# A change to a kernel

A Trainium2 kernel in raw Bass. Each change is traced through the code before it is run; then its result is given, and at the end why.

## The inputs

From the reference program:

~~~python
kernel_name = 'mk_lm_tower_d2_tok_ids512_r4_9d9d85'
~~~

The reference program's inputs, by name, type and shape:

~~~text
x: int32 [8, 256]
L0_tok_embed: float32 [8000, 128]
L0_tok_Wq: float32 [4, 128, 128]
L0_tok_bq: float32 [4, 128]
L0_tok_Wk: float32 [4, 128, 128]
L0_tok_bk: float32 [4, 128]
L0_tok_Wv: float32 [4, 128, 128]
L0_tok_bv: float32 [4, 128]
L0_tok_Wo: float32 [4, 128, 128]
L0_tok_bo: float32 [4, 128]
L0_tok_W1: float32 [4, 128, 512]
L0_tok_b1: float32 [4, 512]
L0_tok_W2: float32 [4, 512, 128]
L0_tok_b2: float32 [4, 128]
L0_tok_g1: float32 [4, 128]
L0_tok_be1: float32 [4, 128]
L0_tok_g2: float32 [4, 128]
L0_tok_be2: float32 [4, 128]
L0_tok_gf: float32 [128]
L0_tok_bf: float32 [128]
L0_attn_norm_gamma: float32 [128]
L0_attn_norm_beta: float32 [128]
L0_attn_w_qkv: float32 [128, 48]
L0_attn_w_out: float32 [16, 128]
L0_attn_b_out: float32 [128]
L0_attn_w_conv: float32 [1, 1, 33, 1]
L0_ffn_pin_w: float32 [256, 128]
L0_ffn_pin_b: float32 [128]
L0_ffn_router_w: float32 [128, 8]
L0_ffn_router_b: float32 [8]
L0_ffn_w1: float32 [8, 128, 512]
L0_ffn_b1: float32 [8, 512]
L0_ffn_w2: float32 [8, 512, 128]
L0_ffn_b2: float32 [8, 128]
L0_ffn_pout_w: float32 [128, 256]
L0_ffn_pout_b: float32 [256]
L0_ffn_ln_g: float32 [128]
L0_ffn_ln_b: float32 [128]
L1_attn_Wq: float32 [8, 128, 128]
L1_attn_bq: float32 [8, 128]
L1_attn_Wk: float32 [8, 128, 128]
L1_attn_bk: float32 [8, 128]
L1_attn_Wv: float32 [8, 128, 128]
L1_attn_bv: float32 [8, 128]
L1_attn_Wo: float32 [1024, 128]
L1_ffn_r_w1: float32 [128, 32]
L1_ffn_r_b1: float32 [32]
L1_ffn_r_w2: float32 [32, 3]
L1_ffn_r_b2: float32 [3]
L1_ffn_wq0: float32 [128, 128]
L1_ffn_wk0: float32 [128, 128]
L1_ffn_wv0: float32 [128, 128]
L1_ffn_wo0: float32 [128, 128]
L1_ffn_wq1: float32 [128, 128]
L1_ffn_wk1: float32 [128, 64]
L1_ffn_wv1: float32 [128, 64]
L1_ffn_wo1: float32 [128, 128]
L1_ffn_wq2: float32 [128, 128]
L1_ffn_wk2: float32 [128, 16]
L1_ffn_wv2: float32 [128, 16]
L1_ffn_wo2: float32 [128, 128]
~~~

## The kernel

This version passes the check below. Parts that the changes do not touch are left out, as marked.

~~~python
from contextlib import ExitStack
import concourse.bass as bass
from concourse import mybir
class Names:
    pass
F32 = mybir.dt.float32
BF16 = mybir.dt.bfloat16
I32 = mybir.dt.int32
ACT = mybir.ActivationFunctionType
ALU = mybir.AluOpType
AX = mybir.AxisListType
P = 128
B, S, D = 8, 256, 128
TOK = B * S
TILES = TOK // P
PAIRS = B // 2
PW = 2 * S
H, DK = 8, 16
# ... lines 19 to 29 left out
        self.eng, self.sem, self.n = eng, sem, 0
# ... lines 31 to 48 left out
PINV_ITERS = 6
# ... lines 50 to 57 left out
    order = [("F", 0), ("F", 1), ("F", 2), ("VT",), ("H", 0), ("F", 3), ("VO",), ("H", 1), ("N", 0), ("NT", 0), ("H", 2), ("N", 1),
             ("QK", 0), ("NT", 1), ("VW", 0), ("H", 3), ("NR", 0), ("NR", 1), ("NR", 2), ("N", 2), ("QK", 1), ("NT", 2), ("L", 0), ("N", 3), ("VW", 1),
             ("S2", 0), ("QK", 2), ("NT", 3), ("L", 1), ("M2", 0), ("E2", 0), ("QK", 3),
             ("A2", 0), ("S2", 1), ("L", 2), ("M2", 1), ("AT", 0), ("E2", 1), ("S31", 0), ("S2", 2), ("L", 3),
             ("A2", 1), ("M2", 2), ("E2", 2), ("S31", 1), ("S2", 3), ("M31", 0), ("E31", 0), ("AT", 1), ("M2", 3), ("E2", 3),
             ("A2", 2), ("AT", 2), ("S31", 2), ("M31", 1), ("A2", 3), ("AT", 3), ("E31", 1), ("M31", 2), ("SC",), ("NR", 3), ("ET", 0), ("S31", 3),
# ... lines 64 to 74 left out
def mixer_places(order):
    bank, before, last, used = {}, {}, {}, {}
# ... lines 77 to 87 left out
        bank[item], before[item] = i, last.get(i)
        last[i], used[i] = item, n
    return bank, before
def token_mixer(nc, m, t, f, sem, settle, banks, stack):
    def sb(name, shape, dt=F32):
        return stack.enter_context(nc.sbuf_tensor(name, shape, dt))
    rows, cols, wqkv = sb("mx_rows", [P, 3, D]), sb("mx_cols", [P, 2]), sb("mx_wqkv", [P, 3 * DK])
    wqk = sb("mx_wqk", [P, KROW + DK])
    wout, wvT, vo = sb("mx_wout", [DK, D]), sb("mx_wvT", [DK, P]), sb("mx_vo", [P, D])
    T, X = sb("mx_T", [P, PAIRS, 4, D]), m.X
# ... lines 98 to 115 left out
    order = mixer_order()
    place, before = mixer_places(order)
# ... lines 118 to 126 left out
        kind, g = key[0], key[-1]
# ... lines 128 to 130 left out
            return sem["vo_copied"], 2
# ... lines 132 to 138 left out
    with nc.Block() as block:
# ... lines 140 to 175 left out
                    pe.wait_ge(sem["vo_copied"], 1)
# ... lines 177 to 185 left out
                    pe.wait_ge(sem["xT_ready"], g + 1)
# ... lines 187 to 191 left out
                    pe.wait_ge(sem["vo_copied"], 2)
# ... lines 193 to 263 left out
                    product("B", hf, a, a).then_inc(sem["b_ready"], 1)
                    if it == 0:
                        pe.wait_ge(sem["scaled"], 2)
# ... lines 267 to 309 left out
        def _(act):
            for item in order:
# ... lines 312 to 314 left out
                    act.activation(wvT[:, :], bank_of(("VO",))[0:DK, 0:P], ACT.Copy).then_inc(sem["vo_copied"], 1)
                elif kind == "VO":
                    act.wait_ge(sem["vo_turned"], 2)
                    act.activation(vo[:, :], bank_of(item)[:, P:2 * P], ACT.Copy).then_inc(sem["vo_copied"], 1)
                elif kind == "F":
                    act.wait_ge(sem["f_rstd"], g + 1)
                    for i in range(4):
                        ins = act.activation(T[:, g, i], m.R[:, 4 * g + i, :], ACT.Identity,
                                             scale=frs[:, g, i:i + 1], bias=fnb[:, g, i:i + 1])
                    ins.then_inc(sem["f_xhat"], 1)
                elif kind == "N":
                    act.wait_ge(sem["x_rstd"], g + 1)
                    act.wait_ge(sem["h_ready"], g + 1)
                    for i in range(4):
                        ins = act.activation(T[:, g, i], m.R[:, 4 * g + i, :], ACT.Identity,
                                             scale=xrs[:, g, 1, i:i + 1], bias=xnb[:, g, 1, i:i + 1])
# ... lines 331 to 336 left out
                                   ).then_inc(sem["xT_ready"], 1)
# ... lines 338 to 349 left out
                elif kind == "E31":
# ... lines 351 to 353 left out
                    for i in range(4):
                        ins = act.activation(e1[:, g, i // 2, i % 2, :], bank[:, S + i * LM:S + (i + 1) * LM], ACT.Exp,
                                             bias=nmax[:, g, 1 + i:2 + i], accum_out=sums[:, g, 2 + i:3 + i])
# ... lines 357 to 360 left out
                elif kind == "ET":
# ... lines 362 to 366 left out
                    act.activation(e1T[:, g].rearrange("p k n -> p (k n)"), bank[:, 2 * P:4 * P], ACT.Copy).then_inc(sem["e_copied"], 1)
# ... lines 368 to 380 left out
                elif kind == "B":
                    _, it, hf = item
                    act.wait_ge(sem["g_ready"], 2 * it + hf + 1)
                    act.activation(gg[:, half[hf], :], pinv_bank("G", hf), ACT.Copy).then_inc(sem["g_copied"], 1)
# ... lines 385 to 389 left out
                elif kind == "X":
                    act.wait_ge(sem["r_rstd"], g + 1)
                    for i in range(4):
                        ins = act.activation(X[:, 4 * g + i, :], m.R[:, 4 * g + i, :], ACT.Identity,
                                             scale=frs[:, g, i:i + 1], bias=fnb[:, g, i:i + 1])
# ... lines 395 to 404 left out
                elif kind == "HN":
                    act.wait_ge(sem["h_psum"], PAIRS + 1)
                    act.activation(f.hT[:, MT_:MTOK], bank_of(item)[:, 0:B], ACT.Identity, bias=pinb[:, 0:1]).then_inc(sem["hT_ready"], 1)
        @block.vector
        def _(dve):
# ... lines 410 to 418 left out
            def inner(it, hf, kind):
# ... lines 420 to 427 left out
                    dve.scalar_tensor_tensor(out=d[:, h, :], in0=pinv_bank("B", hf), scalar=-0.25, in1=a7[:, h, :], op0=ALU.mult, op1=ALU.add
                                             ).then_inc(sem["d_ready"], 1)
                else:
                    last = it == PINV_ITERS - 1
                    for i, (name, zz) in enumerate((("ZT", zT),) if last else (("Z", z), ("ZT", zT))):
                        dve.wait_ge(sem["zz_ready"], 4 * it + hf + 1 if last else 2 * n + i + 1)
                        dve.scalar_tensor_tensor(out=zz[:, h, :], in0=zz[:, h, :], scalar=3.25, in1=pinv_bank(name, hf),
                                                 op0=ALU.mult, op1=ALU.add).then_inc(sem["z_ready"], 1)
            for item in order:
# ... lines 437 to 446 left out
                elif kind == "H":
# ... lines 448 to 451 left out
                    dve.tensor_tensor(pairof(m.R, g), T[:, g], bc4(rows[:, 1, :]), ALU.add).then_inc(sem["h_ready"], 1)
# ... lines 453 to 491 left out
                elif kind == "Z0":
# ... lines 493 to 500 left out
                    for src, dst in ((a2T, z), (a2, zT)):
                        dve.tensor_scalar(dst[:, :, :], src[:, :, :], allmax[:, 3:4], None, ALU.mult).then_inc(sem["scaled"], 1)
# ... lines 503 to 561 left out
                    pool.tensor_tensor(fnb[:, g, :], fnb[:, g, :], frs[:, g, :], ALU.mult).then_inc(sem["r_rstd"], 1)
                elif kind == "X":
                    pool.wait_ge(sem["x_ready"], g + 1)
                    pool.tensor_tensor(pairof(m.R, g), pairof(m.R, g), pairof(X, g), ALU.add)
# ... lines 566 to 571 stand in the diff
        return stack.enter_context(nc.sbuf_tensor(name, shape, dt))
    f = Names()
    f.hT, f.rw = sb("hT", [P, MTILES * P]), sb("rw", [P, EXPERTS])
    f.rb, f.b2 = sb("rb", [P, 2, EXPERTS]), sb("b2", [EXPERTS, P])
# ... lines 576 to 587 left out
    f.padded = ((f.inv8[0:B, :, :], t.all["inv8"]), (f.inv8[B:B + 2, :, :], t.all["ramp"].unsqueeze(1).broadcast_to([2, B, S])),
# ... lines 589 to 592 left out
UNITS = 12
THIRDS_LAST = (2, 0, 1)
PAIR_AT = (3, 0, 1, 2)
# ... lines 596 to 603 stand in the diff
    hT, rw, rb, b2, w1, w2, b1 = f.hT, f.rw, f.rb, f.b2, f.w1, f.w2, f.b1
    lg, oh1, oh2, key = (sb(n, [P, MTILES, EXPERTS]) for n in ("lg", "oh1", "oh2", "key"))
    gates = sb("gates", [P, EXPERTS, MTILES])
# ... lines 607 to 617 left out
    order = back_order()
# ... lines 619 to 622 left out
    def tile_at(n):
        return B if n == 0 else 2 * PAIR_AT[(n - 1) // 2] + (n - 1) % 2
    def turned(n):
        return banks[:, (0, 1, 7)[n % 3], 0:2 * P]
    def turned_out(eng, n):
# ... lines 628 to 633 stand in the diff
    def one(e):
        return slice(e, e + 1)
    def route(dve):
        chain = Link(dve, sem["dve_chain"])
        wide = lambda x: x.unsqueeze(2).broadcast_to([P, MTILES, EXPERTS])
        every = lambda x: x.unsqueeze(1).broadcast_to([P, MTILES, EXPERTS])
        dve.memset(accT[:, MTOK:], 0.0)
        dve.wait_ge(sem["logits_ready"], 1)
        chain.step(dve.tensor_tensor(lg[:, :, :], banks[:, 7, 0:MTILES * EXPERTS].rearrange("p (i e) -> p i e", e=EXPERTS),
# ... lines 643 to 662 left out
    with nc.Block() as block:
        @block.sync
        def _(sp):
# ... lines 666 to 677 left out
            def gates_of(e):
                if e >= 2:
                    sp.wait_ge(gates_load[e % 2], 16 * (e // 2))
                sp.dma_start(every_gate[:, e, :], rows[e:e + 1, :].broadcast_to([P, MTOK])).then_inc(gates_load[e % 2], 16)
# ... lines 682 to 697 left out
            for dst, src in m.loads_ahead:
                sp.dma_start(dst, src).then_inc(sem["loaded_ahead"], 16)
# ... lines 700 to 704 left out
            sp.wait_ge(sem["loaded_ahead"], 16 * len(m.loads_ahead))
        @block.tensor
        def _(pe):
# ... lines 708 to 748 left out
            for kind, i in order:
# ... lines 750 to 759 left out
                elif kind == "IV":
                    b = tile_at(i + 1)
                    turned_out(pe, i + 1)
                    for kt in range(2):
                        c = ((i % 2) * 2 + kt) * P
                        o = banks[:, 2 + i // 2, c:c + P]
                        for r in range(2):
# ... lines 767 to 772 stand in the diff
                        pe.wait_ge(sem["xT_ready"], i - 1)
                    for k in range(4):
                        ins = pe.transpose(banks[:, 6 + i % 2, k * P:(k + 1) * P], m.T[:, 4 * PAIR_AT[i] + k, :], m.ident[:, :])
                    ins.then_inc(sem["lin_ready0"], 1)
        @block.scalar
        def _(act):
            for e in range(EXPERTS):
# ... lines 780 to 784 left out
                for c in range(4):
                    for k in range(3):
# ... lines 787 to 796 left out
                        act.activation(hid[:, j, c, third(k)], banks[:, n % 4, 0:THIRD], ACT.Gelu,
                                       bias=b1[:, j, c:c + 1]).then_inc(sem["hid_ready"], 1)
            for kind, i in order:
                if kind == "DN":
                    k = THIRDS_LAST[i]
                    act.wait_ge(sem["down_ready"], 3 * (EXPERTS - 1) + i + 1)
                    act.activation(accT[:, third(k)], banks[:, 4 + k, 0:THIRD], ACT.Copy).then_inc(sem["acc_copied"], 1)
                elif kind == "OF" and i >= OF_DVE:
                    act.wait_ge(sem["of_ready"], i + 1)
                    act.activation(*copy_out(i), ACT.Copy).then_inc(sem["of_act"], 1)
                elif kind == "XH":
                    act.wait_ge(sem["g_rstd"], i + 1)
                    for k in range(4):
                        ins = act.activation(m.X[:, 4 * PAIR_AT[i] + k, :], banks[:, 2 + i, k * P:(k + 1) * P], ACT.Identity,
                                             scale=rs[:, 0, i, k:k + 1], bias=nb[:, 0, i, k:k + 1])
                    ins.then_inc(sem["ot_copied"], 1)
                elif kind == "T":
                    act.wait_ge(sem["rstd_ready"], i + 1)
                    for k in range(4):
# ... lines 816 to 821 stand in the diff
                    act.activation(m.xT[:, g * PW:(g + 1) * PW], banks[:, 6 + i % 2, :], ACT.Copy).then_inc(sem["xT_ready"], 1)
        @block.vector
        def _(dve):
# ... lines 825 to 841 left out
            for kind, i in order:
# ... lines 843 to 845 left out
                elif kind == "SG":
                    dve.wait_ge(sem["ot_ready"], 2 * i + 2)
                    statistics(0, i, lambda k: banks[:, 2 + i, k * P:(k + 1) * P]).then_inc(sem["g_stats"], 1)
                elif kind == "AF":
                    g = PAIR_AT[i]
                    dve.wait_ge(sem["ot_copied"], i + 1)
                    dve.wait_ge(sem["bias_added"], g + 1)
# ... lines 853 to 858 stand in the diff
            pool.wait_ge(sem["loaded"], 16 * len(m.loads))
            for i in range(PAIRS):
                pool.tensor_tensor(pairof(m.R, i), pairof(m.R, i), bc4(beta), ALU.add).then_inc(sem["bias_added"], 1)
            for kind, i in order:
                if kind in ("SG", "AF"):
# ... lines 864 to 885 left out
WH = 8
WIDE_STEPS = ("WT", "VO", "P", "SC", "T", "AV")
HEAD_LOADS = 4
def head_loads(t, m, j, head):
    return ((m.l1_wqk[:, j], t.all["l1_qk"][head].rearrange("a p i n -> (a p) i n")),
            (m.l1_cols[:, j, :], t.all["l1_cols"][head].rearrange("a p i -> (a p) i")),
            (m.l1_wvT[:, j], t.all["l1_vT"][head].rearrange("a p n -> (a p) n")),
            (m.l1_wo[:, j], t.all["l1_o"][head].rearrange("a p n -> (a p) n")))
def wide_order():
# ... lines 895 to 902 stand in the diff
        if h + 1 < WH:
            if b < 2:
# ... lines 905 to 927 stand in the diff
    scale = float(D) ** -0.5
    units, order, act_order, dve_order = wide_order()
    uses = [x for x in order if x[0] in ("WT", "VO", "P")]
    turn = {key: (n % 2, n // 2) for n, key in enumerate(uses)}
    at_turn = {v: k for k, v in turn.items()}
# ... lines 933 to 943 stand in the diff
        eng.wait_ge(sem["turned_act"] if n % 2 else sem["turned_dve"], n // 2 + 1)
    def head_loaded(eng, h):
        if h >= 2:
            eng.wait_ge(sem["heads_loaded0"] if h % 2 == 0 else sem["heads_loaded1"], 16 * HEAD_LOADS * (h // 2))
    with nc.Block() as block:
# ... lines 949 to 955 stand in the diff
                sp.dma_start(dst, src).then_inc(sem["loaded_ahead"], 16)
            chosen.sync_options(sp)
            for step, g in LAST_HEAD["sync"]:
                chosen.sync(sp, step, g)
            chosen.sync_end(sp)
            sp.wait_ge(sem["loaded_ahead"], 16 * len(last_loads))
            sp.wait_ge(sem["heads_loaded0"], 16 * HEAD_LOADS * (WH // 2 - 1))
            sp.wait_ge(sem["heads_loaded1"], 16 * HEAD_LOADS * (WH // 2 - 1))
# ... lines 964 to 970 left out
        def _(pe):
# ... lines 972 to 978 left out
            for item in order:
                if item[0] == "WT":
# ... lines 981 to 983 left out
                    for i in range(2):
                        ins = pe.transpose(bank[:, i * D:(i + 1) * D], wqk[:, h % 2, i, :], m.ident[:, :])
                    filled(item, ins)
                elif item[0] == "VO":
# ... lines 988 to 996 stand in the diff
                    pe.matmul(bank[:, 258:386], bv_wide[:, j, :], wo[:, j, :], start=True, stop=True)
                    filled(item, pe.matmul(bank[:, 386:387], bq_wide[:, j, :], scaled[:, j, 1:2], start=True, stop=True))
                elif item[0] == "P":
# ... lines 1000 to 1007 stand in the diff
                        for a in range(2):
                            c = g * PW + (2 * i + a) * P
                            ins = pe.matmul(bank[:, a * (D + 1):(a + 1) * (D + 1)], m.xT[:, c:c + P], vo[:, j, :],
                                            start=True, stop=True)
                    filled(item, ins)
# ... lines 1013 to 1019 stand in the diff
                        c = b * S + qt * P
                        ins = pe.matmul(sc[:, n % 3, qt * S:(qt + 1) * S], tq[:, h % 2, c:c + P], m.xT[:, b * S:(b + 1) * S],
                                        start=True, stop=True)
                    ins.then_inc(sem["sc_ready"], 1)
                elif item[0] == "T":
                    n = item[1]
                    pe.wait_ge(sem["exp_ready"], n + 1)
                    if n:
                        turned_out(pe, n - 1)
                    for kt in range(2):
                        for qt in range(2):
                            c = kt * S + qt * P
                            ins = pe.transpose(tr[:, c:c + P], probs[:, n % 4, qt, kt * P:(kt + 1) * P], m.ident[:, :])
                    ins.then_inc(sem["turned_ready"], 1)
                elif item[0] == "AV":
# ... lines 1035 to 1041 stand in the diff
                        for kt in range(2):
                            ins = pe.matmul(av[:, n % 2, qt * D:(qt + 1) * D], pT[:, n % 2, kt, qt * P:(qt + 1) * P],
                                            vp[:, h % 2, 2 * b + kt, 0:D], start=(kt == 0), stop=(kt == 1))
                    ins.then_inc(sem["av_ready"], 1)
                else:
                    chosen.tensor(pe, *item)
        @block.scalar
        def _(act):
            for item in act_order:
                if item[0] == "WT":
# ... lines 1052 to 1059 stand in the diff
                    ready(act, item)
                    act.activation(wT[:, j].rearrange("p i n -> p (i n)"), lin[:, turn[item][0], 0:2 * D], ACT.Copy
                                   ).then_inc(sem["weights_turned"], 1)
                elif item[0] == "VO":
# ... lines 1064 to 1070 stand in the diff
                    act.activation(vo[:, j, :], bank[:, 129:258], ACT.Copy)
# ... lines 1072 to 1079 stand in the diff
                    act.activation(tq[:, h % 2, g * PW:(g + 1) * PW], lin[:, turn[item][0], :], ACT.Identity,
                                   scale=scale, bias=both[:, h % 2, D:D + 1]).then_inc(sem["q_ready"], 1)
                elif item[0] == "SC":
                    n = item[1]
# ... lines 1084 to 1087 left out
                    for qt in range(2):
                        ins = act.activation(probs[:, n % 4, qt, :], sc[:, n % 3, qt * S:(qt + 1) * S], ACT.Exp,
                                             bias=shift[:, n % 3, qt:qt + 1], accum_out=sums[:, n % 4, qt:qt + 1])
# ... lines 1091 to 1093 left out
                elif item[0] == "T" and item[1] % 2:
# ... lines 1095 to 1098 left out
                    act.activation(pT[:, n % 2].rearrange("p k q -> p (k q)"), tr[:, :], ACT.Copy
                                   ).then_inc(sem["turned_act"], 1)
        @block.vector
        def _(dve):
            chain, c_chain = Link(dve, sem["dve_chain"]), Link(dve, sem["g_dve"])
            for item in dve_order:
# ... lines 1105 to 1111 stand in the diff
                    dve.tensor_tensor(vp[:, h % 2, k:k + 2, :], lin[:, turn[item][0], 0:2 * (D + 1)].rearrange("p (a n) -> p a n", a=2),
                                      bvo[:, h % 2, :].unsqueeze(1).broadcast_to([P, 2, D + 1]), ALU.add).then_inc(sem["v_ready"], 1)
                elif item[0] == "SC":
                    n = item[1]
                    h, b = units[n]
                    dve.wait_ge(sem["sc_ready"], n + 1)
                    if n >= 3:
# ... lines 1119 to 1125 stand in the diff
                    for qt in range(2):
                        of_row = vp[:, h % 2, 2 * b + qt, D:D + 1]
                        ins = dve.scalar_tensor_tensor(out=shift[:, n % 3, qt:qt + 1], in0=nmax[:, n % 3, qt:qt + 1], scalar=of_row,
# ... lines 1129 to 1132 left out
                elif item[0] == "T" and item[1] % 2 == 0:
# ... lines 1134 to 1235 left out
def route_memory(nc, t, stack):
    r = Names()
    def sb(name, shape, dt=F32):
        return stack.enter_context(nc.sbuf_tensor(name, shape, dt))
# ... lines 1240 to 1243 left out
    r.logits, r.key, r.top = sb("r_lg", [P, 2, OPTIONS]), sb("r_key", [P, 2, OPTIONS]), sb("r_top", [P, 2, 2])
    r.base, r.row, r.share = sb("r_base", [P, 1]), sb("r_row", [P, 2]), sb("r_share", [P, 1])
    r.index = sb("r_index", [P, B], I32)
# ... lines 1247 to 1252 left out
def chosen_attention(nc, m, r, sem, banks, stack, prefix, out):
    def sb(name, shape, dt=F32):
        return stack.enter_context(nc.sbuf_tensor(prefix + name, shape, dt))
# ... lines 1256 to 1275 left out
    def ready(eng, step, g):
        if (step, g) in turn:
            bank, i = turn[(step, g)]
            eng.wait_ge(lin_sem[bank], i + 1)
# ... lines 1280 to 1286 left out
    def sync(sp, step, g):
# ... lines 1288 to 1291 left out
        elif step in ("lq", "lk"):
# ... lines 1293 to 1300 left out
        elif step in ("x0", "x1"):
            b = int(step[1])
            sp.wait_ge(sem["g_mrow_sb"], 2 * g + b + 1)
            sp.dma_start(packed[MROW:TROW, 0, g % G_SLOTS, :, b * S:(b + 1) * S],
                         mT[0:3 * H, b, :].unsqueeze(1).broadcast_to([3 * H, H, S])).then_inc(mrow[b], 16)
        elif step in ("so0", "so1"):
# ... lines 1307 to 1309 left out
    def sync_options(sp):
        rows = r.options.rearrange("(p o) n -> p o n", o=OPTIONS)
        sp.wait_ge(sem["loaded_ahead"], 16 * len(r.loads))
# ... lines 1313 to 1321 left out
    def constants(pool, chain):
# ... lines 1323 to 1330 left out
        pool.wait_ge(sem["loaded_ahead"], 16 * len(r.loads))
# ... lines 1332 to 1336 left out
    def tensor(pe, step, g):
        def use():
            bank, i = turn[(step, g)]
# ... lines 1340 to 1347 stand in the diff
        if step == "nT":
            pe.wait_ge(sem["g_norm"], g + 1)
            bank = use()
            for i in range(4):
                ins = pe.transpose(bank[:, i * P:(i + 1) * P], m.X[:, 4 * g + i, :], m.ident[:, :])
# ... lines 1353 to 1371 left out
        elif step in ("Aq", "Ak"):
# ... lines 1373 to 1387 left out
        elif step[0] == "M" and step[1] != "T":
# ... lines 1389 to 1394 left out
            else:
                pe.wait_ge(sem["exp_ready"], B * WH)
# ... lines 1397 to 1401 left out
        elif step in ("MT0", "MT1"):
# ... lines 1403 to 1408 left out
        elif step[0] == "S":
# ... lines 1410 to 1416 left out
            else:
                pe.wait_ge(sem["added"], B * WH)
# ... lines 1419 to 1423 left out
        elif step[0:2] == "AV":
# ... lines 1425 to 1428 left out
            if j == 0:
# ... lines 1430 to 1432 left out
                else:
                    pe.wait_ge(sem["turned_dve"], B * WH // 2)
                    pe.wait_ge(sem["turned_act"], B * WH // 2)
# ... lines 1436 to 1439 left out
        elif step in ("T10", "T11"):
# ... lines 1441 to 1448 left out
        elif step in ("T20", "T21"):
# ... lines 1450 to 1455 left out
        elif step in ("C10", "C11"):
# ... lines 1457 to 1463 left out
    def scalar(act, step, g):
        if step == "nc":
            ready(act, "nT", g)
            act.activation(m.xT[:, g * PW:(g + 1) * PW], lin[turn[("nT", g)][0]], ACT.Copy).then_inc(sem["g_xT"], 1)
        elif step == "mc":
            ready(act, "mm", g)
            act.activation(r.mean[:, g, :], lin[turn[("mm", g)][0]][:, 0:2], ACT.Copy).then_inc(sem["g_mean_sb"], 1)
        elif step == "rr":
# ... lines 1472 to 1474 left out
            act.activation(r.hidden[:, g % 2], lin[turn[("mm", g)][0]][0:RH, 8:10].unsqueeze(2).broadcast_to([RH, 2, P]), ACT.Relu,
                           bias=r.b1[:, 0:1]).then_inc(sem["g_hidden_sb"], 1)
        elif step in ("pq", "pk"):
# ... lines 1478 to 1481 left out
            act.activation(parts[:, k, g % 2, 0 if k else 2], lin[turn[("Ak" if k else "Aq", g)][0]], ACT.Copy).then_inc(sem["g_first"], 1)
        elif step in ("yq", "yk"):
            k = int(step == "yk")
            act.wait_ge(sem["g_rest"], 2 * g + k + 1)
            act.activation(parts[:, k, g % 2, 1], rest[:, k], ACT.Copy).then_inc(sem["g_second"], 1)
        elif step == "Vc":
# ... lines 1488 to 1490 left out
            act.activation(v[:, 4 * (g % 2):4 * (g % 2) + 4, :, 0:DK].rearrange("p a h d -> p (a h) d"),
                           lin[turn[("V", g)][0]].rearrange("p (a d) -> p a d", d=DK), ACT.Copy).then_inc(sem["g_v"], 1)
        elif step in ("mt0", "mt1"):
# ... lines 1494 to 1497 left out
            act.activation(mT[0:3 * H, b, :], lin[turn[("MT%d" % b, g)][0]].bitcast(BF16)[0:3 * H, 0:S], ACT.Copy).then_inc(sem["g_mrow_sb"], 1)
# ... lines 1499 to 1504 left out
        elif step in ("O0", "O1"):
# ... lines 1506 to 1508 left out
            act.activation(osb[:, b, :], obank, ACT.Copy).then_inc(sem["g_o"], 1)
        elif step in ("t20", "t21"):
# ... lines 1511 to 1513 left out
            act.activation(oT[:, g % 2, b * S:(b + 1) * S], lin[turn[("T2%d" % b, g)][0]][:, 0:S], ACT.Copy).then_inc(sem["g_oT"], 1)
    def vector(dve, chain, step, g):
        if step == "nd":
            dve.wait_ge(sem["added"], B * (WH - 1) + 2 * g + 2)
# ... lines 1518 to 1526 left out
        elif step == "rd":
# ... lines 1528 to 1540 left out
            dve.tensor_copy(r.index[:, 2 * g:2 * g + 2], r.row[:, :]).then_inc(sem["g_index"], 1)
            dve.wait_ge(sem["g_index"], g + 1)
        elif step in ("rq", "rk"):
# ... lines 1544 to 1557 left out
        elif step in ("TR0", "TR1"):
# ... lines 1559 to 1563 left out
            dve.tensor_tensor(otok[:, b].rearrange("p q (h d) -> p (q h) d", h=H), src[:, :, 0:DK],
                              recip[:, b].unsqueeze(2).broadcast_to([P, 2 * H, DK]), ALU.mult).then_inc(sem["g_otok"], 1)
        elif step in ("C1d0", "C1d1"):
# ... lines 1567 to 1589 left out
        elif step in ("zq", "zk"):
# ... lines 1591 to 1593 left out
        elif step in ("Mp0", "Mp1"):
# ... lines 1595 to 1608 left out
def counters(nc, stack, stages):
# ... lines 1610 to 1613 left out
    made = [stack.enter_context(nc.semaphore("signal%d" % i)) for i in range(max(place.values()) + 1)]
    first, last = made[0].num, made[-1].num
# ... lines 1616 to 1621 left out
def build(nc, t, out):
    with ExitStack() as stack:
        def sb(name, shape, dt=F32):
            return stack.enter_context(nc.sbuf_tensor(name, shape, dt))
# ... lines 1626 to 1628 left out
        sem = dict(s)
# ... lines 1630 to 1638 left out
        m.loads, m.loads_ahead = [], []
        m.ident, m.identb, m.mhalf = sb("ident", [P, P]), sb("identb", [P, P], BF16), sb("mhalf", [P, 4])
        m.R, m.xT = sb("R", [P, TILES, D]), sb("xT", [P, TOK])
        m.rows = sb("rows", [P, 3, D])
        banks = stack.enter_context(nc.psum_tensor("banks", [P, 8, PW], F32))
        m.norm_scratch = (sb("n_stats", [P, 4, 6]), sb("n_mv", [P, 3, 4, 2]), sb("n_vareps", [P, 3, 4]), sb("n_rstd", [P, 3, 4]),
                          sb("n_nmean", [P, 3, 4]))
        m.bank = [banks[:, 0, :], banks[:, 1, :]]
        sb("spare", [P, 56])
        with ExitStack() as small:
            tok_transformer(nc, m, t, sem, settle, banks, small)
        m.T, m.X = sb("T", [P, TILES, D]), sb("X", [P, TILES, D])
# ... lines 1651 to 1656 stand in the diff
            f = expert_memory(nc, t, experts)
            with ExitStack() as small:
                token_mixer(nc, m, t, f, sem, settle, banks, small)
            with ExitStack() as small:
                frequency_experts(nc, m, t, f, sem, settle, banks, small)
        route = route_memory(nc, t, stack)
        sb("g_spare", [P, 120])
        chosen = chosen_attention(nc, m, route, sem, banks, stack, "g_", out)
        wide_attention(nc, m, t, sem, banks, stack, route.loads, chosen)
        settle()
def packed_memory(nc, stack, prefix):
    return stack.enter_context(nc.sbuf_tensor(prefix + "packed", [P, 2, PAIRS, H, PW], BF16))
def attention_memory(nc, m, banks, stack, prefix):
    def sb(name, shape, dt=F32):
        return stack.enter_context(nc.sbuf_tensor(prefix + name, shape, dt))
# ... lines 1672 to 1689 left out
LAYER_PAIRS = LAYERS * PAIRS
# ... lines 1691 to 1725 left out
def places_of(engine):
    rows = [(STARTS[g] + at, step, g) for step, at in PLACES[engine] for g in range(LAYER_PAIRS)]
    last = LAYER_PAIRS - PAIRS
    return [(step, g) for _, step, g in sorted(rows) if (g < last or step not in ("C5", "C5c")) and (g < PAIRS or step not in START_STEPS)
            and (g >= 2 or step != "GA")]
def token_layers(nc, block, m, t, sem, banks, stack):
    def sb(name, shape, dt=F32):
        return stack.enter_context(nc.sbuf_tensor(name, shape, dt))
# ... lines 1734 to 1738 left out
    order = {engine: places_of(engine) for engine in PLACES}
# ... lines 1740 to 1761 left out
    def lin_ready(eng, step, g):
        if (step, g) in turn:
            bank, i = turn[(step, g)]
            eng.wait_ge(sem["lin_ready"][bank], i + 1)
    def read_out(step, g):
# ... lines 1767 to 1777 left out
        if step == "C5":
            return sem["xT_ready"], PAIRS + g + 1
        return sem[{"V": "v_ready", "C2": "x1T_ready", "XT": "xT_ready"}[step]], g + 1
    @block.sync
    def _(sp):
# ... lines 1783 to 1791 left out
        for step, g in order["sync"]:
            if step == "W":
                layer = layer_of(g) + 1
                if g % PAIRS == 0 and layer < LAYERS:
                    if layer >= 2:
                        for name, loads in w.loads(t, layer - 1):
                            sp.wait_ge(sem[name], 16 * (layer - 1) * len(loads))
                        sp.wait_ge(sem["xT_ready"], PAIRS * layer)
# ... lines 1800 to 1809 left out
            elif step in ("x0", "x1"):
                b = int(step[1])
                sp.wait_ge(sem["mrow_sb"], mrow_at[(b, g)] + 1)
                sp.dma_start(m.packed[MROW:TROW, 0, g % PAIRS, :, b * S:(b + 1) * S],
                             m.mT[0:3 * H, b, :].unsqueeze(1).broadcast_to([3 * H, H, S])).then_inc(sem["mrow"][b], 16)
# ... lines 1815 to 1821 left out
    def _(pe):
# ... lines 1823 to 1829 left out
        for step, g in order["pe"]:
# ... lines 1831 to 1837 left out
            elif step in ("Aq", "Ak", "V"):
                pe.wait_ge(sem["xT_ready"], g + 1)
# ... lines 1840 to 1870 left out
            elif step[0] == "S":
# ... lines 1872 to 1878 left out
                for i in range(2):
                    h = 4 * hq + 2 * hp + i
                    scores = m.sbank[:, n % 2, i * S:(i + 1) * S]
# ... lines 1882 to 1890 left out
                    pe.wait_ge(sem["v_ready"], g + 1)
# ... lines 1892 to 1945 left out
    def _(act):
        for step, g in order["scalar"]:
# ... lines 1948 to 1951 left out
            elif step in ("pq", "pk"):
# ... lines 1953 to 1956 left out
                act.activation(m.parts[:, k, g % 2, 0 if k else 2], lin[turn[("Ak" if k else "Aq", g)][0]], ACT.Identity,
                               bias=w.qk_bias(l, k)).then_inc(sem["q_ready"], 1)
# ... lines 1959 to 2010 left out
                               ).then_inc(sem["xT_ready"], 1)
# ... lines 2012 to 2026 left out
                dve.wait_ge(sem["q_ready"], first_at[(k, g)] + 1)
# ... lines 2028 to 2040 left out
                ins.then_inc(sem["v_ready"], 1)
# ... lines 2042 to 2157 left out
def tok_transformer(nc, m, t, sem, settle, banks, stack):
    def sb(name, shape, dt=F32):
        return stack.enter_context(nc.sbuf_tensor(name, shape, dt))
# ... lines 2161 to 2316 left out
    t.ids, t.ident, t.positions, t.embed = aps["ids"], aps["ident"], aps["positions"], aps["L0_tok_embed"]
# ... lines 2318 to 2323 left out
~~~

## The check

Each version is built for the chip and then run in the instruction-level simulator with its race detector on. The run must end, and the outputs must be finite and agree with the reference within bounds. A version can fail by a data race, a semaphore race, a deadlock, NaN or inf, wrong values, a read of memory that it has not written, or a refusal by the build. The simulator fills memory that was never written with NaN and refuses most reads of bytes that still belong to an earlier tile.

## Change 1, to the kernel above

~~~diff
--- before.py
+++ after.py
@@ -566,6 +566,7 @@
     settle()
 MOE_SEMS = ("logits_ready chosen weights_exp gates_ready gates_turned gates_copied "
             "rows_stored gates_load0 gates_load1 up_loaded w2_loaded up_ready hid_ready gated down_ready acc_copied of_ready of_dve of_act ot_ready ot_copied g_stats g_rstd "
+            "head_rows head_turned head_vo head_ready0 head_ready1 head_ready2 head_ready3 head_q head_v "
             "dve_chain pool_chain act_chain").split()
 def expert_memory(nc, t, stack):
     def sb(name, shape, dt=F32):
@@ -596,8 +597,9 @@
 OF_DVE = 4
 def back_order():
     return [("DN", 0), ("DN", 1), ("OF", 0), ("OF", 1), ("OF", 2), ("DN", 2), ("OF", 3), ("IV", 0), ("OF", 4), ("IV", 1), ("OF", 5), ("OF", 6), ("SG", 0),
-            ("IV", 2), ("IV", 3), ("OF", 7), ("OF", 8), ("XH", 0), ("SG", 1), ("IV", 4), ("IV", 5), ("AF", 0), ("XH", 1), ("SG", 2), ("T", 0), ("IV", 6), ("IV", 7),
-            ("AF", 1), ("XH", 2), ("TR", 0), ("SG", 3), ("T", 1), ("AF", 2), ("XH", 3), ("TR", 1), ("T", 2), ("AF", 3), ("TR", 2), ("T", 3), ("TR", 3)]
+            ("IV", 2), ("IV", 3), ("OF", 7), ("OF", 8), ("WT", 0), ("XH", 0), ("SG", 1), ("IV", 4), ("IV", 5), ("AF", 0), ("VO", 0), ("XH", 1), ("SG", 2), ("T", 0), ("IV", 6), ("IV", 7),
+            ("AF", 1), ("XH", 2), ("TR", 0), ("SG", 3), ("T", 1), ("AF", 2), ("XH", 3), ("Pt", 0), ("P0", 0), ("P1", 0), ("TR", 1), ("T", 2),
+            ("Pt", 1), ("AF", 3), ("P0", 1), ("P1", 1), ("TR", 2), ("Pt", 2), ("P0", 2), ("P1", 2), ("T", 3), ("TR", 3)]
 def frequency_experts(nc, m, t, f, sem, settle, banks, stack):
     def sb(name, shape, dt=F32):
         return stack.enter_context(nc.sbuf_tensor(name, shape, dt))
@@ -628,6 +630,29 @@
         eng.wait_ge(*((sem["of_act"], n - OF_DVE + 1) if n >= OF_DVE else (sem["of_dve"], n + 1)))
     def copy_out(n):
         return (of_last[0:B, :], turned(n)[0:B, 0:P]) if n == 0 else (of[:, tile_at(n), :], turned(n))
+    scaled, wT, both, vo, bvo = m.l1_scaled[:, 0], m.l1_wT[:, 0], m.l1_both[:, 0], m.l1_vo[:, 0], m.l1_bvo[:, 0]
+    head_cols, bv_wide, bq_wide = m.l1_cols[:, 0], m.l1_bv_wide[:, 0], m.l1_bq_wide[:, 0]
+    head_scale = float(D) ** -0.5
+    head_uses = [(0, "WT"), (0, "VO")] + [(i, kind) for i in range(PAIRS - 1) for kind in ("Pt", "P0", "P1")]
+    head_ready = [sem["head_ready%d" % i] for i in range(4)]
+    def head_bank(kind, i):
+        n = head_uses.index((i, kind))
+        return (n, n + 1) if n < 2 else ((n - 2) % 4, (n - 2) // 4 + (2 if (n - 2) % 4 < 2 else 1))
+    def head_filled(kind, i, ins):
+        ins.then_inc(head_ready[head_bank(kind, i)[0]], 1)
+    def head_wait(eng, kind, i):
+        eng.wait_ge(head_ready[head_bank(kind, i)[0]], head_bank(kind, i)[1])
+    def head_free(eng, kind, i):
+        n = head_uses.index((i, kind))
+        if n < 2:
+            turned_out(eng, 6 + n)
+        elif n < 4:
+            eng.wait_ge(sem["head_turned"] if n == 2 else sem["head_vo"], 1)
+        elif n < 6:
+            eng.wait_ge(sem["ot_copied"], n - 3)
+        else:
+            j, last = head_uses[n - 4]
+            eng.wait_ge(*((sem["head_q"], j + 1) if last == "Pt" else (sem["head_v"], 2 * j + int(last[1]) + 1)))
     def parts_of(tile):
         last = [k for k in range(3) if k * THIRD < (tile + 1) * P and tile * P < (k + 1) * THIRD]
         return 1 + max(THIRDS_LAST.index(k) for k in last)
@@ -767,6 +792,35 @@
                             pe.matmul(o, inv[:, r * S + kt * P:r * S + (kt + 1) * P], of[:, b, r * P:(r + 1) * P], start=(r == 0), stop=False)
                         ins = pe.matmul(o, inv8[:, b, kt * P:(kt + 1) * P], of_last[:, :], start=False, stop=True)
                     ins.then_inc(sem["ot_ready"], 1)
+                elif kind == "WT":
+                    pe.wait_ge(sem["loaded_ahead"], 16 * len(m.loads_ahead))
+                    head_free(pe, kind, i)
+                    for k in range(2):
+                        ins = pe.transpose(banks[:, 0, k * D:(k + 1) * D], m.l1_wqk[:, 0, k, :], m.ident[:, :])
+                    head_filled(kind, i, ins)
+                elif kind == "VO":
+                    bank = banks[:, 1, :]
+                    head_free(pe, kind, i)
+                    pe.wait_ge(sem["head_turned"], 1)
+                    pe.wait_ge(sem["head_rows"], 1)
+                    pe.matmul(bank[:, 0:D], wT[:, 0, :], wT[:, 1, :], start=True, stop=True)
+                    pe.matmul(bank[:, D:D + 1], wT[:, 1, :], scaled[:, 0:1], start=True, stop=True)
+                    pe.matmul(bank[:, 129:257], m.l1_wvT[:, 0, :], m.l1_wo[:, 0, :], start=True, stop=True)
+                    pe.matmul(bank[:, 257:258], wT[:, 0, :], scaled[:, 1:2], start=True, stop=True)
+                    pe.matmul(bank[:, 258:386], bv_wide, m.l1_wo[:, 0, :], start=True, stop=True)
+                    head_filled(kind, i, pe.matmul(bank[:, 386:387], bq_wide, scaled[:, 1:2], start=True, stop=True))
+                elif kind in ("Pt", "P0", "P1"):
+                    bank, c = banks[:, head_bank(kind, i)[0], :], PAIR_AT[i] * PW
+                    head_free(pe, kind, i)
+                    pe.wait_ge(sem["head_vo"], 1)
+                    pe.wait_ge(sem["xT_ready"], i + 1)
+                    if kind == "Pt":
+                        ins = pe.matmul(bank, both[:, 0:D], m.xT[:, c:c + PW], start=True, stop=True)
+                    else:
+                        for a in range(2):
+                            k = c + (2 * int(kind[1]) + a) * P
+                            ins = pe.matmul(bank[:, a * (D + 1):(a + 1) * (D + 1)], m.xT[:, k:k + P], vo, start=True, stop=True)
+                    head_filled(kind, i, ins)
                 elif kind == "TR":
                     pe.wait_ge(sem["xhat_ready"], i + 1)
                     if i >= 2:
@@ -816,6 +870,25 @@
                         ins = act.activation(m.T[:, 4 * PAIR_AT[i] + k, :], m.R[:, 4 * PAIR_AT[i] + k, :], ACT.Identity,
                                              scale=rs[:, 1, i, k:k + 1], bias=nb[:, 1, i, k:k + 1])
                     ins.then_inc(sem["xhat_ready"], 1)
+                elif kind == "WT":
+                    act.wait_ge(sem["loaded_ahead"], 16 * len(m.loads_ahead))
+                    act.activation(bv_wide, head_cols[:, 2:3].broadcast_to([P, D]), ACT.Copy)
+                    act.activation(bq_wide, head_cols[:, 0:1].broadcast_to([P, D]), ACT.Copy)
+                    act.mul(scaled, head_cols[:, 0:2], head_scale).then_inc(sem["head_rows"], 1)
+                    head_wait(act, kind, i)
+                    act.activation(wT.rearrange("p i n -> p (i n)"), banks[:, 0, 0:2 * D], ACT.Copy).then_inc(sem["head_turned"], 1)
+                elif kind == "VO":
+                    head_wait(act, kind, i)
+                    act.activation(both, banks[:, 1, 0:129], ACT.Copy)
+                    act.activation(vo, banks[:, 1, 129:258], ACT.Copy)
+                    act.activation(bvo, banks[:, 1, 258:387], ACT.Copy).then_inc(sem["head_vo"], 1)
+                elif kind == "Pt":
+                    c = PAIR_AT[i] * PW
+                    if i == 0:
+                        act.wait_ge(sem["head_vo"], 1)
+                    head_wait(act, kind, i)
+                    act.activation(m.l1_tq[:, 0, c:c + PW], banks[:, head_bank(kind, i)[0], :], ACT.Identity,
+                                   scale=head_scale, bias=both[:, D:D + 1]).then_inc(sem["head_q"], 1)
                 elif kind == "TR":
                     act.wait_ge(sem["lin_ready0"], i + 1)
                     g = PAIR_AT[i]
@@ -853,6 +926,13 @@
                     chain.step(dve.tensor_tensor(pairof(m.X, g), pairof(m.X, g), bc4(gamma), ALU.mult))
                     chain.step(dve.tensor_tensor(pairof(m.R, g), pairof(m.R, g), pairof(m.X, g), ALU.add))
                     statistics(1, i, lambda k: m.R[:, 4 * g + k, :]).then_inc(sem["stats_ready"], 1)
+                elif kind in ("P0", "P1"):
+                    k = 4 * PAIR_AT[i] + 2 * int(kind[1])
+                    dve.wait_ge(sem["head_vo"], 1)
+                    head_wait(dve, kind, i)
+                    dve.tensor_tensor(m.l1_vp[:, 0, k:k + 2, :],
+                                      banks[:, head_bank(kind, i)[0], 0:2 * (D + 1)].rearrange("p (a n) -> p a n", a=2),
+                                      bvo.unsqueeze(1).broadcast_to([P, 2, D + 1]), ALU.add).then_inc(sem["head_v"], 1)
         @block.gpsimd
         def _(pool):
             chain = Link(pool, sem["pool_chain"])
@@ -895,8 +975,8 @@
     def projections_of(h):
         return [("P", h, g, i) for g in range(PAIRS) for i in ("t", 0, 1)]
     units = [(h, b) for h in range(WH) for b in range(B)]
-    order = [("WT", 0), ("VO", 0)] + projections_of(0)
-    act_order = list(order)
+    order, act_order = [], []
+    left = [("P", 0, PAIR_AT[-1], i) for i in ("t", 0, 1)]
     for n in range(WIDE_HEAD):
         h, b = divmod(n, B)
         between = [None, None]
@@ -905,23 +985,20 @@
                 between[0] = ("WT", "VO")[b], h + 1
             else:
                 between = projections_of(h + 1)[2 * (b - 2):2 * (b - 1)]
+        if n < len(left):
+            between.insert(0, left[n])
         scores = ("SC", n)
         turns = ("T", n - 2) if n >= 2 else None
         values = ("AV", n - 3) if n >= 3 else None
-        order += [x for x in (scores, turns, between[0], values, between[1]) if x]
-        act_order += [x for x in (turns, between[0], scores, values, between[1]) if x]
+        order += [x for x in (scores, turns, *between[:-1], values, between[-1]) if x]
+        act_order += [x for x in (turns, *between[:-1], scores, values, between[-1]) if x]
     return units, order + list(LAST_HEAD["pe"]), act_order + list(LAST_HEAD["scalar"]), order + list(LAST_HEAD["vector"])
 def wide_attention(nc, m, t, sem, banks, stack, last_loads, chosen):
     def sb(name, shape, dt=F32):
         return stack.enter_context(nc.sbuf_tensor(name, shape, dt))
     wqk, wvT, wo, cols = m.l1_wqk, m.l1_wvT, m.l1_wo, m.l1_cols
-    scaled = sb("l1_scaled", [P, 2, 2])
-    wT = sb("l1_wT", [P, 2, 2, D])
-    both = sb("l1_both", [P, 2, D + 1])
-    vo, bvo = sb("vo", [P, 2, D + 1]), sb("bvo", [P, 2, D + 1])
-    bv_wide, bq_wide = sb("bv_wide", [P, 2, D]), sb("bq_wide", [P, 2, D])
-    tq = sb("l1_tq", [P, 2, TOK])
-    vp = sb("vp", [P, 2, TILES, D + 1])
+    scaled, wT, both, vo, bvo = m.l1_scaled, m.l1_wT, m.l1_both, m.l1_vo, m.l1_bvo
+    bv_wide, bq_wide, tq, vp = m.l1_bv_wide, m.l1_bq_wide, m.l1_tq, m.l1_vp
     nmax, sums, rsum = sb("l1_nmax", [P, 3, 2]), sb("l1_sums", [P, 4, 2]), sb("l1_rsum", [P, 2, 2])
     shift = sb("l1_shift", [P, 3, 2])
     probs, pT = sb("l1_probs", [P, 4, 2, S]), sb("l1_pT", [P, 2, 2, S])
@@ -933,11 +1010,15 @@
     sc, tr, av, lin = banks[:, 0:3, :], banks[:, 3, :], banks[:, 4:6, :], banks[:, 6:8, :]
     def read_out(key):
         if key[0] == "WT":
-            return sem["weights_turned"], key[1] + 1
+            return sem["weights_turned"], key[1]
         if key[0] == "VO":
-            return sem["vo_copied"], key[1] + 1
+            return sem["vo_copied"], key[1]
         h, g, i = key[1:]
-        return (sem["q_ready"], 4 * h + g + 1) if i == "t" else (sem["v_ready"], 8 * h + 2 * g + i + 1)
+        return (sem["q_ready"], queries(h, g)) if i == "t" else (sem["v_ready"], values(h, 2 * g + i))
+    def queries(h, g):
+        return 4 * (h - 1) + g + 2 if h else int(g == PAIR_AT[-1])
+    def values(h, b):
+        return 8 * (h - 1) + b + 3 if h else max(0, b - 2 * PAIR_AT[-1] + 1) if b // 2 == PAIR_AT[-1] else 0
     def ready(eng, key):
         eng.wait_ge(sem["lin_ready0"] if turn[key][0] == 0 else sem["lin_ready1"], turn[key][1] + 1)
     def turned_out(eng, n):
@@ -949,7 +1030,8 @@
         @block.sync
         def _(sp):
             for h in range(2, WH):
-                sp.wait_ge(sem["vo_copied"], h - 1)
+                if h > 2:
+                    sp.wait_ge(sem["vo_copied"], h - 2)
                 for dst, src in head_loads(t, m, h % 2, slice(h, h + 1)):
                     sp.dma_start(dst, src).then_inc(sem["heads_loaded0"] if h % 2 == 0 else sem["heads_loaded1"], 16)
             for dst, src in last_loads:
@@ -988,9 +1070,9 @@
                     h = item[1]
                     j = h % 2
                     bank = use(item)
-                    pe.wait_ge(sem["weights_turned"], h + 1)
+                    pe.wait_ge(sem["weights_turned"], h)
                     pe.matmul(bank[:, 0:D], wT[:, j, 0, :], wT[:, j, 1, :], start=True, stop=True)
-                    pe.wait_ge(sem["rows_ready"], h + 1)
+                    pe.wait_ge(sem["rows_ready"], h)
                     pe.matmul(bank[:, D:D + 1], wT[:, j, 1, :], scaled[:, j, 0:1], start=True, stop=True)
                     pe.matmul(bank[:, 129:257], wvT[:, j, :], wo[:, j, :], start=True, stop=True)
                     pe.matmul(bank[:, 257:258], wT[:, j, 0, :], scaled[:, j, 1:2], start=True, stop=True)
@@ -1000,8 +1082,8 @@
                     _, h, g, i = item
                     j = h % 2
                     bank = use(item)
-                    if g == 0:
-                        pe.wait_ge(sem["vo_copied"], h + 1)
+                    if h and g == 0:
+                        pe.wait_ge(sem["vo_copied"], h)
                     if i == "t":
                         ins = pe.matmul(bank, both[:, j, 0:D], m.xT[:, g * PW:(g + 1) * PW], start=True, stop=True)
                     else:
@@ -1013,7 +1095,8 @@
                 elif item[0] == "SC":
                     n = item[1]
                     h, b = units[n]
-                    pe.wait_ge(sem["q_ready"], 4 * h + b // 2 + 1)
+                    if queries(h, b // 2):
+                        pe.wait_ge(sem["q_ready"], queries(h, b // 2))
                     if n >= 3:
                         pe.wait_ge(sem["exp_ready"], n - 2)
                     for qt in range(2):
@@ -1035,7 +1118,8 @@
                     n = item[1]
                     h, b = units[n]
                     turned_out(pe, n)
-                    pe.wait_ge(sem["v_ready"], 8 * h + b + 1)
+                    if values(h, b):
+                        pe.wait_ge(sem["v_ready"], values(h, b))
                     if n >= 2:
                         pe.wait_ge(sem["added"], n - 1)
                     for qt in range(2):
@@ -1052,8 +1136,8 @@
                     h = item[1]
                     j = h % 2
                     head_loaded(act, h)
-                    if h >= 2:
-                        act.wait_ge(sem["vo_copied"], h - 1)
+                    if h > 2:
+                        act.wait_ge(sem["vo_copied"], h - 2)
                     act.activation(bv_wide[:, j, :], cols[:, j, 2:3].broadcast_to([P, D]), ACT.Copy)
                     act.activation(bq_wide[:, j, :], cols[:, j, 0:1].broadcast_to([P, D]), ACT.Copy)
                     act.mul(scaled[:, j, :], cols[:, j, 0:2], scale).then_inc(sem["rows_ready"], 1)
@@ -1064,7 +1148,7 @@
                     h = item[1]
                     j = h % 2
                     if h >= 2:
-                        act.wait_ge(sem["v_ready"], 8 * (h - 1))
+                        act.wait_ge(sem["v_ready"], values(h - 2, B - 1) or values(0, 2 * PAIR_AT[-1] + 1))
                     ready(act, item)
                     bank = lin[:, turn[item][0], :]
                     act.activation(both[:, j, :], bank[:, 0:129], ACT.Copy)
@@ -1072,8 +1156,8 @@
                     act.activation(bvo[:, j, :], bank[:, 258:387], ACT.Copy).then_inc(sem["vo_copied"], 1)
                 elif item[0] == "P" and item[3] == "t":
                     _, h, g, i = item
-                    if g == 0:
-                        act.wait_ge(sem["vo_copied"], h + 1)
+                    if h and g == 0:
+                        act.wait_ge(sem["vo_copied"], h)
                         if h >= 2:
                             act.wait_ge(sem["sc_ready"], B * (h - 1))
                     ready(act, item)
@@ -1105,7 +1189,8 @@
                 if item[0] == "P" and item[3] != "t":
                     _, h, g, i = item
                     ready(dve, item)
-                    dve.wait_ge(sem["vo_copied"], h + 1)
+                    if h:
+                        dve.wait_ge(sem["vo_copied"], h)
                     if h >= 2:
                         dve.wait_ge(sem["av_ready"], B * (h - 1))
                     k = 4 * g + 2 * i
@@ -1119,7 +1204,8 @@
                         dve.wait_ge(sem["shift_ready"], n - 2)
                     dve.tensor_reduce(nmax[:, n % 3, :], sc[:, n % 3, :].rearrange("p (a k) -> p a k", a=2), AX.X, ALU.max,
                                       negate=True).then_inc(sem["row_max"], 1)
-                    dve.wait_ge(sem["v_ready"], 8 * h + b + 1)
+                    if values(h, b):
+                        dve.wait_ge(sem["v_ready"], values(h, b))
                     dve.wait_ge(sem["row_max"], n + 1)
                     if n >= 3:
                         dve.wait_ge(sem["exp_ready"], n - 2)
@@ -1340,8 +1426,8 @@
             if i:
                 pe.wait_ge(*read_out(*at_turn[(bank, i - 1)]))
             else:
-                pe.wait_ge(sem["q_ready"], PAIRS * WH)
-                pe.wait_ge(sem["v_ready"], B * WH)
+                pe.wait_ge(sem["q_ready"], PAIRS * (WH - 1) + 1)
+                pe.wait_ge(sem["v_ready"], B * (WH - 1) + 2)
             return lin[bank]
         def filled(ins):
             ins.then_inc(lin_sem[turn[(step, g)][0]], 1)
@@ -1651,6 +1737,10 @@
         m.loads = [(m.rows[:, 0:2, :], t.all["ffn_rows"].broadcast_to([P, 2, D]))]
         m.l1_wqk, m.l1_cols = sb("l1_wqk", [P, 2, 2, D]), sb("l1_cols", [P, 2, 3])
         m.l1_wvT, m.l1_wo = sb("l1_wvT", [P, 2, D]), sb("l1_wo", [P, 2, D])
+        m.l1_scaled, m.l1_wT, m.l1_both = sb("l1_scaled", [P, 2, 2]), sb("l1_wT", [P, 2, 2, D]), sb("l1_both", [P, 2, D + 1])
+        m.l1_vo, m.l1_bvo = sb("vo", [P, 2, D + 1]), sb("bvo", [P, 2, D + 1])
+        m.l1_bv_wide, m.l1_bq_wide = sb("bv_wide", [P, 2, D]), sb("bq_wide", [P, 2, D])
+        m.l1_tq, m.l1_vp = sb("l1_tq", [P, 2, TOK]), sb("vp", [P, 2, TILES, D + 1])
         for j in range(2):
             m.loads_ahead += head_loads(t, m, j, slice(j, j + 1))
         with ExitStack() as experts:
~~~

### Trace

1. The hunks in order.
 - `MOE_SEMS`: nine new names, `head_rows` to `head_v`.
 - `back_order`: adds `WT`, `VO`, and `Pt`, `P0`, `P1` for i = 0, 1, 2.
 - `frequency_experts` helpers: `head_uses`, `head_bank`, `head_filled`, `head_wait`, `head_free`, over PSUM banks 0 to 3 and `head_ready0` to `head_ready3`.
 - Tensor queue: the new fills. Scalar queue: the copies out of WT, VO and Pt. Vector queue: the copies out of P0 and P1.
 - `wide_order`: head 0 keeps only pair `PAIR_AT[-1]` = 2.
 - `wide_attention`: buffers come from `m`; the thresholds on `weights_turned`, `vo_copied`, `rows_ready`, `q_ready`, `v_ready` are lowered.
 - `chosen_attention`: the first-use waits are lowered.
 - `build`: nine buffers are allocated before the expert stage.

2. The schedule on the three queues. `head_uses` is WT(n=0), VO(1), Pt0(2), P00(3), P10(4), Pt1(5), P01(6), P11(7), Pt2(8), P02(9), P12(10). In `back_order` WT follows `("OF", 8)`, VO follows `("AF", 0)`, and Pt0 follows `("XH", 3)`. The queues walk the same list, each taking its own kinds.

3. WT on the tensor queue. `head_free` with n = 0 calls `turned_out(pe, 6)`, which waits `of_act` >= 6-4+1 = 3. `turned(6)` uses bank (0,1,7)[0] = 0, the bank WT writes. The later OF tiles 7 and 8 use banks 1 and 7. Does anything else still read bank 0? No printed line of the new order does, so reuse is ordered by that wait. The two transposes write 256 columns of fp32, 1 KiB, inside one bank.

4. WT on the scalar queue. It waits for `loaded_ahead`, writes `bv_wide`, `bq_wide` and `scaled`, and increments `head_rows`. Then `head_wait(act, "WT", 0)`: `head_bank` with n = 0 gives `(n, n + 1)` = (0, 1), so the wait is `head_ready0` >= 1. The tensor queue's `head_filled` gives that one increment. `head_turned` becomes 1.

5. VO on the tensor queue. `turned_out(pe, 7)` waits `of_act` >= 4; tile 7 lies in bank 1. It then waits `head_turned` >= 1 and `head_rows` >= 1, both given in step 4. Six matmuls write columns 0 to 386 of bank 1, which are 387 of 512, so they fit. `head_filled` uses `head_bank(...)[0]` = 1, so `head_ready1` becomes 1.

6. VO on the scalar queue. The line is `head_wait(act, kind, i)`, meaning `eng.wait_ge(head_ready[1], head_bank("VO", 0)[1])`. Which threshold does the helper return? The line reads `return (n, n + 1) if n < 2 else (...)`. With n = 1 the result is (1, 2). The wait is therefore `head_ready1` >= 2, while step 5 raised it only to 1.

7. Can a second increment of `head_ready1` come? The other uses of bank 1 satisfy (n-2) % 4 = 1: n = 3 (P00) and n = 7 (P11). Their own counts are 0//4... evaluated exactly, (3-2)//4 + 2 = 2 and (7-2)//4 + 2 = 3. So the count for n = 3 takes VO as the first fill of bank 1, which disagrees with VO's threshold of 2. For bank 0 the same formulas give WT 1, Pt0 2 and P01 3, which agree. Banks 2 and 3 start with P10 and Pt1 at 1.

8. Could P00 be issued ahead of the scalar VO step and supply the second increment? On the tensor queue P00 first runs `head_free` with n = 3: `eng.wait_ge(sem["head_turned"] if n == 2 else sem["head_vo"], 1)`, so `head_vo` >= 1. It next runs `pe.wait_ge(sem["head_vo"], 1)`. Pt0, ahead of it in the same queue, also waits `head_vo` >= 1. `head_vo` has one incrementing line: the `bvo` copy on the scalar queue, which stands after the `head_wait` of step 6. The Trainium skill's architecture page says each engine has its own instruction stream and meets the others only through semaphores, so nothing passes a blocked wait in its own stream.

9. Could another source raise `head_ready1`? The name is new, and in the printed code only `head_filled` increments the four `head_ready` semaphores. `counters` maps names to physical semaphores in lines left out. Sharing inside one stage would break the passing names as well, so the verdict uses the printed increments: one reachable, two wanted.

10. The cycle closes. The scalar queue stands at VO wanting `head_ready1` = 2 with the value 1. The tensor queue goes on through XH's predecessors, IV 6 and IV 7, then stops at Pt0 on `head_vo` = 0. The scalar queue never reaches `("XH", 1)`, so `ot_copied` stays at 1 and the vector queue stops at `("AF", 1)`. `settle` after the block cannot be passed.

11. The remaining places, briefly.
 - Bank hand-over for later uses: P10 waits `ot_copied` >= 1 for bank 2, and Pt1 waits `ot_copied` >= 2 for bank 3, matching XH reading `banks[:, 2 + i]`.
 - P01 (n = 6) follows Pt0 by `head_q` >= 1, and P11 follows P00 by `head_v` >= 1. These are consistent.
 - `m.xT` is read behind `xT_ready` >= i+1, which is incremented in `PAIR_AT` order.
 - `queries(0, 2)` = 1, `queries(1, 0)` = 2, `values(0, 5)` = 2, `values(1, 0)` = 3. The final waits are 4·7+1 = 29 and 8·7+2 = 58. These agree with the increments left in `wide_attention`.
 - Operands: DVE and ScalarE read PSUM and write SBUF, which is legal; each DVE add has one PSUM input.

12. Space. About 40 KiB of buffers, mostly `l1_tq` (16384 bytes) and `vp` (16512 bytes), now live during the expert stage. The total cannot be formed from the printed lines, so a refusal stays possible without evidence for it.

13. Weighing. The wait of step 6 cannot be met on any schedule: one increment exists before it and the second lies behind its own consequence. No race was found among the accesses before it. The forecast is a deadlock in the expert stage, with the scalar queue stuck at VO.

Verdict before the run: it deadlocks (chance of passing: 3 in 100).

### Result

The version deadlocked.

~~~text
DeadlockException: Deadlock detected!
simulate(): machine quiescent with 33 timeline(s) still parked — deadlock:
  core 0 I-10266: parked on SemWait { wait: SyncWait { sync_type: semaphore, id: 137, ant_name: Some("signal37"), wait_mode: sem_ge_imm, wait_value: Some(2), wait_reg: None }, receive_overhead_ns: 8 }
  core 0 I-10626: parked on SemWait { wait: SyncWait { sync_type: semaphore, id: 131, ant_name: Some("signal31"), wait_mode: sem_ge_imm, wait_value: Some(2), wait_reg: None }, receive_overhead_ns: 11 }
  core 0 I-10734: parked on SemWait { wait: SyncWait { sync_type: semaphore, id: 147, ant_name: Some("signal47"), wait_mode: sem_ge_imm, wait_value: Some(2), wait_reg: None }, receive_overhead_ns: 35 }
[cut]
~~~

## Trying a fix

Step 6 found it: `head_bank` wants 2 of `head_ready1` for VO, which supplies the first increment. One printed wait for 2 is likely this one, the others likely waits behind it; `counters` is left out, the message cut. VO needs threshold 1, as P00 already counts from 2.

~~~diff
--- before.py
+++ after.py
@@ -638,5 +638,5 @@
     def head_bank(kind, i):
         n = head_uses.index((i, kind))
-        return (n, n + 1) if n < 2 else ((n - 2) % 4, (n - 2) // 4 + (2 if (n - 2) % 4 < 2 else 1))
+        return (n, 1) if n < 2 else ((n - 2) % 4, (n - 2) // 4 + (2 if (n - 2) % 4 < 2 else 1))
     def head_filled(kind, i, ins):
         ins.then_inc(head_ready[head_bank(kind, i)[0]], 1)
~~~

VO's fill raises `head_ready1` to 1, its copy then gives `head_vo`, and Pt0 can start. The thresholds become 1, 2, 3, 4 for bank 0, 1, 2, 3 for bank 1, and 1, 2 for banks 2 and 3, equal to the fills. The patch adds no buffer. The deadlock hid the later projections and the lowered counts of `wide_attention`; their printed arithmetic agrees, but left-out waits could still hold a second fault. Chance of passing: 88 in 100.

The patched version passed the check.

The pass confirms that VO's threshold caused the deadlock, and that the later projections and lowered counts let the check end correctly; the patched version was not run on a chip. The patch cures the fault: VO's copy still waits for VO's fill. It gives up no overlap and no part of the change. No other printed place needs mending. That the other printed waits stand behind VO's remains a guess.

## Why change 1 failed

The deciding rule is in the code: a threshold must be reached by increments that do not lie behind it. The Trainium skill's page on debugging hangs lists unsatisfiable semaphore waits as a usual cause of a hang, so a chip would hang too (not run). Before the change, VO of head 0 ran in `wide_attention`, where `ready` waits for `turn[key][1] + 1`. There `turn` takes its second entry from `n // 2`, which counts the fills of each of the two banks from zero.

The trace in hindsight. The forecast was right. Step 6 decided it, and steps 7 and 8 closed off the second increment.

One step is false. Step 10 says the tensor queue "stops at Pt0 on `head_vo` = 0". In `back_order`, `("TR", 0)` stands before `("Pt", 0)`, and its first line is `pe.wait_ge(sem["xhat_ready"], i + 1)`. The increment comes from the scalar queue's `("T", 0)`, which follows VO, so the tensor queue stops at TR 0. The scalar queue stays blocked at VO all the same.

Step 9 rests on left-out lines of `counters`, and step 12 on a total that cannot be formed. The result settles step 12 for this build: it was not refused, and the run reached the deadlock. The patched version bears out step 9, since it changes only VO's threshold; WT's stays 1.

To carry over. When a change gives several fills of rotating PSUM banks one counting semaphore per bank, count for each bank which fill is its first, second and third, and compare each consumer's threshold with that count, the first fill of every bank included.
